# A change to a kernel

A Trainium2 kernel in raw Bass. Each change is traced through the code before it is run; then its result is given, and at the end why.

## The inputs

The reference program's inputs, by name, type and shape:

~~~text
x: float32 [4, 512, 512]
ctx_1024: float32 [4, 512, 256]
L0_xattn_in_proj_w: float32 [512, 256]
L0_xattn_conv_w: float32 [512, 4]
L0_xattn_conv_b: float32 [512]
L0_xattn_x_proj_w: float32 [48, 512]
L0_xattn_dt_proj_w: float32 [512, 16]
L0_xattn_dt_proj_b: float32 [512]
L0_xattn_A_log: float32 [512, 16]
L0_xattn_D: float32 [512]
L0_ffn_w_gate: float32 [2048, 512]
L0_ffn_w_up: float32 [2048, 512]
L0_ffn_w_down: float32 [512, 2048]
~~~

## The kernel

This version passes the check below. Parts that the changes do not touch are left out, as marked.

~~~python
from contextlib import ExitStack
import numpy as np
import concourse.bass as bass
from concourse import mybir
P = 128
BATCH, SEQ, DIM = 4, 512, 512
CTX = 256
CHAN = 512
NST = 16
TAPS = 4
RANK = 16
HID = 2048
EPS = 1e-5
L = 256
HALVES = SEQ // L
UNITS = BATCH * HALVES
ET = CHAN // P
# ... lines 18 to 45 stand in the diff
        wdt = sb("wdt", [RANK, CHAN])
        cw = sb("cw", [P, ET, TAPS])
        cb = sb("cb", [P, ET])
        dtb = sb("dtb", [P, ET])
        decay = sb("decay", [P, ET, NST])
        dhalf = sb("dhalf", [P, ET])
# ... lines 52 to 54 left out
        ctxs = sb("ctxs", [P, CT, L])
        xch = sb("xch", [P, ET, DIM])
        xin = sb("xin", [P, ET, TAPS - 1 + L])
        nohead = sb("nohead", [P, ET, TAPS - 1])
        u2 = sb("u2", [P, ET, L])
        tmp = sb("tmp", [P, ET, L])
        zs = sb("zs", [P, ET, L])
        xdbl = sb("xdbl", [RANK + 2 * NST, L])
        delta = [sb(f"delta{h}", [P, ET, L]) for h in range(2)]
        du = [sb(f"du{h}", [P, ET, L]) for h in range(2)]
# ... lines 65 to 77 stand in the diff
        zr = sb("zr", [P, ET])
        znb = sb("znb", [P, ET])
        yst = sb("yst", [P, TT, 6])
# ... lines 81 to 93 stand in the diff
        x2_loaded = sem("x2_loaded")
        rows_stored = sem("rows_stored")
        bc_loaded = [sem(f"bc_loaded{i}") for i in range(2)]
        out_stored = sem("out_stored")
        consts_made = sem("consts_made")
        decay_made = sem("decay_made")
        zeros_made = sem("zeros_made")
        proj_done = sem("proj_done")
        xdbl_done = sem("xdbl_done")
# ... lines 103 to 110 stand in the diff
        uth_ready = sem("uth_ready")
        xdbl_ready = sem("xdbl_ready")
        dt_read = sem("dt_read")
        soft_step = sem("soft_step")
        z_ready = sem("z_ready")
# ... lines 116 to 121 stand in the diff
        conv_started = sem("conv_started")
        conv_step = sem("conv_step")
# ... lines 124 to 137 stand in the diff
        yg_ready = sem("yg_ready")
# ... lines 139 to 144 stand in the diff
        block = stack.enter_context(nc.Block())
        def schedule(eng, unit):
            unit(0, 0, False)
            unit(0, 1, False)
            unit(1, 0, False)
            with eng.Fori(0, BATCH - 2) as i:
# ... lines 151 to 155 left out
        def parts(u, inside, jp):
            scans = inside or u < UNITS
            prepares = inside or u < UNITS - 1
            w, q = (u - 1, jp - LAG) if jp >= LAG else (u - 2, SLOTS - LAG + jp)
            feeds = inside or 0 <= w < UNITS
            return scans, prepares, (w, q) if feeds else None
        @block.sync
        def _(sp):
            def load_ctx(u):
                wait(sp, proj_done, 2 * u)
                sp.dma_start(ctxs[:], ctx_t[bass.ds(u, 1)].rearrange("o p c t -> (o p) c t")).then_inc(ctx_loaded, 16)
            def load_xch(b):
# ... lines 168 to 173 stand in the diff
                if jp == 0:
                    sp.wait_ge(rows_stored, 16 * (u + 1))
                wait(sp, input_ready, NST * u + 2 * (jp - 1))
                wait(sp, scaled, NST * u + 2 * (jp - 1))
                src = bc_rows[bass.ds(u, 1), :, 2 * jp:2 * jp + 2, :].rearrange("o a n t -> o a (n t)")
                sp.dma_start(bc[jp % 2][:].rearrange("p a n t -> p a (n t)"),
                             src.broadcast_to([P, 2, 2 * L])).then_inc(bc_loaded[jp % 2], 16)
            def store_rows(u):
                sp.wait_ge(xdbl_ready, u + 1)
                sp.dma_start(bc_rows[bass.ds(u, 1)].rearrange("o a n t -> (o a n) t"),
                             xdbl[RANK:, :]).then_inc(rows_stored, 16)
# ... lines 185 to 203 stand in the diff
                    scans, prepares, ffn = parts(u, inside, jp)
                    if prepares and jp == 0:
                        load_ctx(u + 1)
                        if h == 1:
# ... lines 208 to 213 stand in the diff
                        if scans and (inside or u >= 2):
                            load_x2(u, h)
                    if prepares and jp == 4:
                        store_rows(u + 1)
                    if prepares and jp >= SLOTS - 2:
# ... lines 219 to 224 stand in the diff
        def _(pe):
# ... lines 226 to 232 stand in the diff
                                              win[:, c, et * P:(et + 1) * P], ctxs[:, c, :],
                                              start=(c == 0), stop=(c == CT - 1))
                    if et % 2 == 1:
                        mm.then_inc(proj_done, 1)
            def project_x(u):
                pe.wait_ge(u_ready, u + 1)
                pe.wait_ge(xin_ready, 2 * u + 1)
                for et in range(ET):
                    mm = nc.tensor.matmul(ps_misc[0][0:RANK + 2 * NST, 0:L], wx[:, et, :], u2[:, et, :],
                                          start=(et == 0), stop=(et == ET - 1))
                mm.then_inc(xdbl_done, 1)
            def project_dt(u):
                pe.wait_ge(xin_ready, 2 * u + 2)
                pe.wait_ge(xdbl_ready, u + 1)
                for et in range(ET):
                    mm = nc.tensor.matmul(ps_misc[1 - et // 2][:, (et % 2) * L:(et % 2 + 1) * L],
                                          wdt[:, et * P:(et + 1) * P], xdbl[0:RANK, :], start=True, stop=True)
                    if et % 2 == 1:
                        mm.then_inc(dt_done, 1)
# ... lines 252 to 258 stand in the diff
                                                 ident[:])
                    mm.then_inc(yt_done, 1)
            def transpose_norm(u, h):
                rows = gate[h][:].rearrange("p e t -> p (e t)").rearrange("p (t d) -> p t d", t=TT)
                for t in range(TT):
                    pe.wait_ge(xh_ready, 2 * u + t + 1)
                    for k in range(DT):
# ... lines 266 to 298 stand in the diff
            project_dt(0)
            pe.wait_ge(consts_made, 4)
            def unit(b, h, inside):
                u = HALVES * b + h
# ... lines 303 to 314 stand in the diff
                        project_in(u + 1)
                    if prepares and jp == 4:
                        project_x(u + 1)
                    if prepares and jp == 5:
                        project_dt(u + 1)
# ... lines 320 to 326 stand in the diff
                wait(act, conv_step, (TAPS - 1) * u)
                nc.scalar.activation(xin[:, :, 0:TAPS - 1], xin[:, :, L:L + TAPS - 1] if h else nohead[:],
                                     ACT.Copy).then_inc(head_ready, 1)
                act.wait_ge(head_ready, u + 1)
                for i in range(2):
                    act.wait_ge(proj_done, 2 * u + i + 1)
                    nc.scalar.activation(xin[:, 2 * i:2 * i + 2, TAPS - 1:],
                                         ps_misc[i][:].rearrange("p (e t) -> p e t", e=2), ACT.Copy).then_inc(xin_ready, 1)
            def start_conv(u):
                act.wait_ge(xin_ready, 2 * (u + 1))
                wait(act, xdbl_done, u)
                wait(act, du_ready, u)
                wait(act, acc_started, u)
                for et in range(ET):
                    a = nc.scalar.activation(u2[:, et, :], xin[:, et, 0:L], ACT.Identity, scale=cw[:, et, 0:1],
                                             bias=cb[:, et:et + 1])
                a.then_inc(conv_started, 1)
            def tanh_u(u):
                act.wait_ge(conv_step, (TAPS - 1) * (u + 1))
                wait(act, delta_ready, u)
                nc.scalar.activation(tmp[:], u2[:], ACT.Tanh, scale=0.5).then_inc(uth_ready, 1)
            def norm_z(u, h, b):
                act.wait_ge(znb_ready, b + 1)
                wait(act, zgate_ready, u)
                for et in range(ET):
                    a = nc.scalar.activation(zs[:, et, :], xch[:, et, h * L:(h + 1) * L], ACT.Identity,
                                             scale=zr[:, et:et + 1], bias=znb[:, et:et + 1])
                a.then_inc(z_ready, 1)
            def tanh_z(u):
                act.wait_ge(z_ready, u + 1)
                act.wait_ge(u_ready, u + 1)
                nc.scalar.activation(tmp[:], zs[:], ACT.Tanh, scale=0.5).then_inc(zth_ready, 1)
            def take_rows(u):
                act.wait_ge(xdbl_done, u + 1)
                wait(act, rows_stored, 16 * u)
                wait(act, dt_done, 2 * u)
                nc.scalar.activation(xdbl[:], ps_misc[0][0:RANK + 2 * NST, 0:L], ACT.Copy, scale=0.5).then_inc(xdbl_ready, 1)
            def soften(u, h):
                act.wait_ge(zgate_ready, u + 1)
                for et in range(ET):
                    if et % 2 == 0:
                        act.wait_ge(dt_done, 2 * u + et // 2 + 1)
                    src = ps_misc[1 - et // 2][:, (et % 2) * L:(et % 2 + 1) * L]
                    nc.scalar.activation(delta[h][:, et, :], src, ACT.Relu, bias=dtb[:, et:et + 1])
                    a = nc.scalar.activation(tmp[:, et, :], src, ACT.Abs, bias=dtb[:, et:et + 1])
                    if et % 2 == 1:
                        a.then_inc(dt_read, 1)
                act.wait_ge(dt_read, 2 * (u + 1))
                nc.scalar.activation(tmp[:], tmp[:], ACT.Exp, scale=-1.0).then_inc(soft_step, 1)
                act.wait_ge(soft_step, 2 * u + 1)
                nc.scalar.activation(tmp[:], tmp[:], ACT.Ln, bias=1.0).then_inc(soft_step, 1)
            def start_acc(u, h):
                act.wait_ge(u_ready, u + 1)
                wait(act, yg_ready, u - 1)
                for et in range(ET):
                    a = nc.scalar.activation(acc[h][:, et, :], u2[:, et, :], ACT.Copy, scale=dhalf[:, et:et + 1])
                a.then_inc(acc_started, 1)
# ... lines 384 to 399 stand in the diff
                rows = gate[h][:].rearrange("p e t -> p (e t)").rearrange("p (t d) -> p t d", t=TT)
                for t in range(TT):
# ... lines 402 to 411 stand in the diff
            act.wait_ge(decay_made, 1)
            nc.scalar.activation(decay[:], decay[:], ACT.Copy, scale=-1.0).then_inc(decay_made, 1)
            nc.scalar.activation(dhalf[:], dhalf[:], ACT.Copy, scale=0.5).then_inc(decay_made, 1)
            act.wait_ge(zeros_made, 3)
            act.wait_ge(decay_made, 3)
# ... lines 417 to 436 stand in the diff
                        decays(u + 1, 1 - h, 0)
                    if jp == 0 and (inside or 0 < u <= UNITS):
                        norm_y(u - 1, 1 - h)
                    if jp == LAG - 1 and (inside or 0 < u <= UNITS):
                        take_norm(u - 1)
                    if prepares:
# ... lines 443 to 457 left out
        def _(pool):
            def rstd_z(b):
                pool.wait_ge(stats_step, 2 * (b + 1))
                wait(pool, z_ready, HALVES * b)
                nc.gpsimd.tensor_tensor(zr[:], zmv[:, :, 1], epsilon[:], ALU.add).then_inc(rstd_step, 1)
                pool.wait_ge(rstd_step, 2 * b + 1)
                nc.gpsimd.tensor_tensor(zr[:], zr[:], neghalf[:], ALU.pow).then_inc(rstd_step, 1)
            def rstd_y(u):
                pool.wait_ge(ystats_step, 2 * (u + 1))
                wait(pool, xh_ready, 2 * u)
# ... lines 468 to 482 stand in the diff
            pool.wait_ge(consts_made, 3)
            pool.affine_select(out=ident[:], in_=ident[:], compare_op=ALU.not_equal, fill=1.0, base=0,
# ... lines 485 to 490 stand in the diff
                    scans, prepares, ffn = parts(u, inside, jp)
                    if jp == 0 and (inside or 0 < u <= UNITS):
# ... lines 493 to 500 stand in the diff
        @block.vector
        def _(dve):
            def stats_z(b):
                dve.wait_ge(xch_loaded, 16 * (b + 1))
                wait(dve, znb_ready, b)
                for et in range(ET):
                    i = nc.vector.bn_stats(zst[:, et, :], xch[:, et, :])
# ... lines 508 to 510 left out
                for et in range(ET):
                    i = nc.vector.bn_aggr(zmv[:, et, :], zst[:, et, :])
                i.then_inc(stats_step, 1)
            def shift_z(b):
                dve.wait_ge(rstd_step, 2 * (b + 1))
                nc.vector.scalar_tensor_tensor(znb[:], zmv[:, :, 0], -1.0, zr[:], ALU.mult, ALU.mult).then_inc(znb_ready, 1)
            def convolve(u, taps):
                for tap in taps:
# ... lines 519 to 522 left out
                    for et in range(ET):
                        i = nc.vector.scalar_tensor_tensor(u2[:, et, :], xin[:, et, tap:tap + L], cw[:, et, tap:tap + 1],
                                                           u2[:, et, :], ALU.mult, ALU.add)
                    i.then_inc(conv_step, 1)
            def silu_u(u):
                dve.wait_ge(uth_ready, u + 1)
                nc.vector.scalar_tensor_tensor(u2[:], tmp[:], 1.0, u2[:], ALU.add, ALU.mult).then_inc(u_ready, 1)
            def silu_z(u, h):
                dve.wait_ge(zth_ready, u + 1)
                wait(dve, xht_done, 2 * (u - 1))
                nc.vector.scalar_tensor_tensor(gate[h][:], tmp[:], 1.0, zs[:], ALU.add, ALU.mult).then_inc(zgate_ready, 1)
            def step_u(u, h):
                dve.wait_ge(soft_step, 2 * (u + 1))
# ... lines 536 to 574 stand in the diff
                dve.wait_ge(x2_loaded, 16 * (u + 1))
                for t in range(TT):
                    dve.wait_ge(yt_done, 2 * u + t + 1)
                    nc.vector.tensor_tensor(x2[h][:, t, :], ps_misc[t][:], x2[h][:, t, :], ALU.add).then_inc(x2_ready, 1)
                for t in range(TT):
                    dve.wait_ge(x2_ready, 2 * u + t + 1)
                    i = nc.vector.bn_stats(yst[:, t, :], x2[h][:, t, :])
                i.then_inc(ystats_step, 1)
                dve.wait_ge(ystats_step, 2 * u + 1)
                wait(dve, ynb_ready, u)
                nc.vector.memset(waiter[:], 0.0)
                for t in range(TT):
                    i = nc.vector.bn_aggr(ymv[:, t, :], yst[:, t, :])
                i.then_inc(ystats_step, 1)
# ... lines 589 to 611 stand in the diff
            convolve(0, range(1, TAPS))
# ... lines 613 to 659 stand in the diff
def program(nc, shapes):
    ins = [nc.dram_tensor(f"in_{name}", shape, F32, kind="ExternalInput").ap() for name, shape in shapes]
    out = nc.dram_tensor("out_0", (BATCH, SEQ, DIM), F32, kind="ExternalOutput").ap()
    build(nc, *ins, out)
def kernel(x, ctx_1024, L0_xattn_in_proj_w, L0_xattn_conv_w, L0_xattn_conv_b, L0_xattn_x_proj_w, L0_xattn_dt_proj_w,
           L0_xattn_dt_proj_b, L0_xattn_A_log, L0_xattn_D, L0_ffn_w_gate, L0_ffn_w_up, L0_ffn_w_down):
    import concourse.bacc as bacc
    from concourse.bass_utils import run_bass_kernel_spmd
    def tiled(a):
# ... lines 669 to 674 stand in the diff
        "w_in": tiled(np.asarray(L0_xattn_in_proj_w).T),
        "conv_w": tiled(L0_xattn_conv_w),
        "conv_b": tiled(L0_xattn_conv_b),
        "w_x": tiled(np.asarray(L0_xattn_x_proj_w).T),
        "w_dt": np.asarray(L0_xattn_dt_proj_w).T,
# ... lines 680 to 687 stand in the diff
    nc = bacc.Bacc("TRN2", target_bir_lowering=False, num_devices=1, dynamic_dma_scratch_size=2048)
    program(nc, [(name, a.shape) for name, a in arrays.items()])
    r = run_bass_kernel_spmd(nc, [{f"in_{name}": a for name, a in arrays.items()}], core_ids=[0])
    return np.asarray(r.results[0]["out_0"])
~~~

## The check

Each version is built for the chip and then run in the instruction-level simulator with its race detector on. The run must end, and the outputs must be finite and agree with the reference within bounds. A version can fail by a data race, a semaphore race, a deadlock, NaN or inf, wrong values, a read of memory that it has not written, or a refusal by the build. The simulator fills memory that was never written with NaN and refuses most reads of bytes that still belong to an earlier tile. The race detector takes semaphore waits and drains, with what follows from them, as order. Queue order serves between TensorE's matmuls and transposes, except in the row-tile case below; on another engine it does not order a compute instruction's write after an earlier compute instruction's read, whatever the distance. It also counts as data races, when nothing orders them, two engines on one PSUM bank and 32-partition quadrant, reads included; two matmuls from different row tiles of one tiling mode into one bank and quadrant; and two Pool instructions in which different Q7 cores both read or both write the same 16 partitions, the cores being counted from each operand's start partition. A wait on an engine's compute instruction covers its earlier compute instructions. Most reads of SBUF or PSUM bytes last written under another tensor's name are refused, padding included.

## Change 1, to the kernel above

~~~diff
--- before.py
+++ after.py
@@ -18,28 +18,32 @@
 CT = CTX // P
 DT = DIM // P
 TT = L // P
+HT = HID // P
 SLOTS = 8
 LAG = 2
 XBUF = 4
-PAD = L + 1
+GU = 2 * DT * P
+EARLY = 8
 F32 = mybir.dt.float32
+F32R = mybir.dt.float32r
 ALU = mybir.AluOpType
 ACT = mybir.ActivationFunctionType
 def wait(eng, sem, count):
     if not isinstance(count, int) or count > 0:
         eng.wait_ge(sem, count)
-def build(nc, ctx_t, x, w_in, conv_w, conv_b, w_x, w_dt, dt_b, a_log, d_skip, w_gate, w_up, w_down, out):
+def build(nc, ctx_t, x, w_in, conv_w, conv_b, w_x, w_dt, dt_b, a_log, d_skip, w_gu, w_down, out):
     x_chan = x.rearrange("b (e p) t -> b p e t", p=P)
     x_tok = x.rearrange("b (h t p) d -> (b h) p t d", p=P, t=TT)
     out_tok = out.rearrange("b (h t p) d -> (b h) p t d", p=P, t=TT)
+    low_parts = nc.dram_tensor("low_parts", (HT, P, GU), F32, kind="Internal").ap()
     bc_rows = nc.dram_tensor("bc_rows", (UNITS, 2, NST, L), F32, kind="Internal").ap()
     with ExitStack() as stack:
-        def sb(name, shape):
-            return stack.enter_context(nc.sbuf_tensor(name, shape, F32))
+        def sb(name, shape, dtype=F32):
+            return stack.enter_context(nc.sbuf_tensor(name, shape, dtype))
         def sem(name):
             return stack.enter_context(nc.semaphore(name))
-        wg = sb("wg", [P, DT, HID])
-        wu = sb("wu", [P, DT, HID])
+        whigh = sb("whigh", [P, HT, GU], F32R)
+        wlow = [sb(f"wlow{i}", [P, GU], F32R) for i in range(2)]
         wd = sb("wd", [P, HID // P, DIM])
         win = sb("win", [P, CT, CHAN])
         wx = sb("wx", [P, ET, RANK + 2 * NST])
@@ -65,13 +69,16 @@
         gate = [sb(f"gate{h}", [P, ET, L]) for h in range(2)]
         acc = [sb(f"acc{h}", [P, ET, L]) for h in range(2)]
         x2 = [sb(f"x2{h}", [P, TT, DIM]) for h in range(2)]
-        da = [sb(f"da{i}", [P, ET, PAD]) for i in range(2)]
-        st = [sb(f"st{i}", [P, ET, PAD]) for i in range(XBUF)]
-        carry = sb("carry", [P, NST, ET])
+        st = [sb(f"st{i}", [P, ET, L]) for i in range(XBUF)]
+        pair = sb("pair", [P, ET, L])
+        carry = sb("carry", [P, ET, NST])
+        first = sb("first", [P, ET, NST])
+        passed = sb("passed", [P, ET, NST])
         bc = [sb(f"bc{i}", [P, 2, 2, L]) for i in range(2)]
-        xht = sb("xht", [P, DT, L])
-        th = [sb(f"th{i}", [P, 2 * L]) for i in range(2)]
-        gu = [sb(f"gu{i}", [P, 2 * L]) for i in range(2)]
+        xhigh = sb("xhigh", [P, DT, L], F32R)
+        xlow = sb("xlow", [P, DT, L], F32R)
+        th = [sb(f"th{i}", [P, L]) for i in range(2)]
+        gu = [sb(f"gu{i}", [P, L]) for i in range(2)]
         waiter = sb("waiter", [P, 1])
         zst = sb("zst", [P, ET, 6])
         zmv = sb("zmv", [P, ET, 2])
@@ -81,13 +88,16 @@
         ymv = sb("ymv", [P, TT, 2])
         yr = sb("yr", [P, TT])
         ynb = sb("ynb", [P, TT])
-        ps_gate = [stack.enter_context(nc.psum_tensor(f"ps_gate{i}", [P, 2 * L], F32)) for i in range(2)]
-        ps_up = [stack.enter_context(nc.psum_tensor(f"ps_up{i}", [P, 2 * L], F32)) for i in range(2)]
+        ps_gu = [stack.enter_context(nc.psum_tensor(f"ps_gu{i}", [P, 2 * L], F32)) for i in range(2)]
+        ps_da = [stack.enter_context(nc.psum_tensor(f"ps_da{i}", [P, 2, L], F32)) for i in range(2)]
         ps_down = [stack.enter_context(nc.psum_tensor(f"ps_down{i}", [P, DIM], F32)) for i in range(TT)]
         ps_misc = [stack.enter_context(nc.psum_tensor(f"ps_misc{i}", [P, 2 * L], F32)) for i in range(2)]
         small_loaded = sem("small_loaded")
-        wg_loaded = sem("wg_loaded")
-        wu_loaded = sem("wu_loaded")
+        raw_loaded = [sem(f"raw_loaded{i}") for i in range(2)]
+        high_made = sem("high_made")
+        low_made = sem("low_made")
+        low_stored = [sem(f"low_stored{i}") for i in range(2)]
+        wlow_loaded = [sem(f"wlow_loaded{i}") for i in range(2)]
         wd_loaded = sem("wd_loaded")
         ctx_loaded = sem("ctx_loaded")
         xch_loaded = sem("xch_loaded")
@@ -103,8 +113,7 @@
         dt_done = sem("dt_done")
         yt_done = sem("yt_done")
         xht_done = sem("xht_done")
-        gate_done = sem("gate_done")
-        up_done = sem("up_done")
+        gateup_done = sem("gateup_done")
         down_done = sem("down_done")
         xin_ready = sem("xin_ready")
         head_ready = sem("head_ready")
@@ -116,6 +125,7 @@
         zth_ready = sem("zth_ready")
         acc_started = sem("acc_started")
         decays_ready = sem("decays_ready")
+        first_ready = sem("first_ready")
         xh_ready = sem("xh_ready")
         xht_ready = sem("xht_ready")
         tanh_ready = sem("tanh_ready")
@@ -124,14 +134,17 @@
         rstd_step = sem("rstd_step")
         yrstd_step = sem("yrstd_step")
         scaled = sem("scaled")
+        paired = sem("paired")
         u_ready = sem("u_ready")
         delta_ready = sem("delta_ready")
         du_ready = sem("du_ready")
         stats_step = sem("stats_step")
         znb_ready = sem("znb_ready")
         zgate_ready = sem("zgate_ready")
+        first_made = sem("first_made")
+        passed_on = sem("passed_on")
+        input_ready = sem("input_ready")
         seeded = sem("seeded")
-        input_ready = sem("input_ready")
         scanned = sem("scanned")
         saved = sem("saved")
         added = sem("added")
@@ -139,6 +152,7 @@
         x2_ready = sem("x2_ready")
         ystats_step = sem("ystats_step")
         ynb_ready = sem("ynb_ready")
+        xlow_ready = sem("xlow_ready")
         silu_ready = sem("silu_ready")
         gu_ready = sem("gu_ready")
         out_ready = sem("out_ready")
@@ -168,6 +182,8 @@
                 wait(sp, z_ready, HALVES * b)
                 sp.dma_start(xch[:], x_chan[bass.ds(b, 1)].rearrange("o p e t -> (o p) e t")).then_inc(xch_loaded, 16)
             def load_x2(u, h):
+                if isinstance(u, int) and u < 2:
+                    sp.wait_ge(low_made, HT)
                 wait(sp, out_stored, 16 * (u - 1))
                 sp.dma_start(x2[h][:], x_tok[bass.ds(u, 1)].rearrange("o p t d -> (o p) t d")).then_inc(x2_loaded, 16)
             def load_bc(u, jp):
@@ -185,19 +201,24 @@
             def store_out(w, h):
                 sp.wait_ge(out_ready, 2 * (w + 1))
                 sp.dma_start(out_tok[bass.ds(w, 1)].rearrange("o p t d -> (o p) t d"), x2[h][:]).then_inc(out_stored, 16)
+            def load_raw(tile):
+                wait(sp, low_made, tile - 1)
+                sp.dma_start(x2[tile % 2][:].rearrange("p t d -> p (t d)"), w_gu[tile]).then_inc(raw_loaded[tile % 2], 16)
+            def store_low(tile):
+                sp.wait_ge(low_made, tile + 1)
+                sp.dma_start(low_parts[tile], wlow[tile % 2][:].bitcast(F32)).then_inc(low_stored[tile % 2], 16)
             load_ctx(0)
             for dst, src in ((win, w_in), (cw, conv_w), (cb, conv_b), (dtb, dt_b), (decay, a_log), (dhalf, d_skip),
                              (wx, w_x), (wdt, w_dt)):
                 sp.dma_start(dst[:], src).then_inc(small_loaded, 16)
             load_xch(0)
+            for tile in range(EARLY):
+                load_raw(tile)
+                if tile >= 2:
+                    store_low(tile - 2)
             store_rows(0)
             load_bc(0, 0)
             load_bc(0, 1)
-            load_x2(0, 0)
-            load_x2(1, 1)
-            sp.dma_start(wg[:], w_gate).then_inc(wg_loaded, 16)
-            sp.dma_start(wu[:], w_up).then_inc(wu_loaded, 16)
-            sp.dma_start(wd[:], w_down).then_inc(wd_loaded, 16)
             def unit(b, h, inside):
                 u = HALVES * b + h
                 for jp in range(SLOTS):
@@ -208,6 +229,22 @@
                             load_xch(b + 1)
                     if scans and jp < SLOTS - 2:
                         load_bc(u, jp + 2)
+                    if not inside and u == 0:
+                        share = (HT - EARLY) // SLOTS
+                        for tile in range(EARLY + jp * share, EARLY + (jp + 1) * share):
+                            load_raw(tile)
+                            store_low(tile - 2)
+                        some = slice(jp * HT // SLOTS, (jp + 1) * HT // SLOTS)
+                        sp.dma_start(wd[:, some, :], w_down[:, some, :]).then_inc(wd_loaded, 16)
+                        if jp == SLOTS - 1:
+                            store_low(HT - 2)
+                            store_low(HT - 1)
+                            load_x2(0, 0)
+                            load_x2(1, 1)
+                            for i in range(2):
+                                sp.wait_ge(low_stored[0], 16 * HT // 2)
+                                sp.wait_ge(low_stored[1], 16 * HT // 2)
+                                sp.dma_start(wlow[i][:].bitcast(F32), low_parts[i]).then_inc(wlow_loaded[i], 16)
                     if ffn and ffn[1] == 1:
                         if inside or u >= 2:
                             store_out(u - 2, h)
@@ -219,6 +256,8 @@
                         load_bc(u + 1, jp - (SLOTS - 2))
             schedule(sp, unit)
             store_out(UNITS - 1, (UNITS - 1) % 2)
+            for i in range(2):
+                sp.wait_ge(low_stored[i], 16 * HT // 2)
             sp.wait_ge(rows_stored, 16 * UNITS)
             sp.wait_ge(out_stored, 16 * UNITS)
         @block.tensor
@@ -226,7 +265,7 @@
             def project_in(u):
                 pe.wait_ge(ctx_loaded, 16 * (u + 1))
                 wait(pe, dt_read, 2 * u)
-                wait(pe, xht_ready, 2 * (u - 1))
+                wait(pe, xlow_ready, 2 * (u - 1))
                 for et in range(ET):
                     for c in range(CT):
                         mm = nc.tensor.matmul(ps_misc[et // 2][:, (et % 2) * L:(et % 2 + 1) * L],
@@ -252,7 +291,7 @@
             def transpose_y(u, h, prepared):
                 pe.wait_ge(yg_ready, u + 1)
                 pe.wait_ge(dt_read, 2 * (u + 2) if prepared else 2 * (u + 1))
-                wait(pe, xht_ready, 2 * u)
+                wait(pe, xlow_ready, 2 * u)
                 for t in range(TT):
                     for et in range(ET):
                         mm = nc.tensor.transpose(ps_misc[t][:, et * P:(et + 1) * P], gate[h][:, et, t * P:(t + 1) * P],
@@ -266,33 +305,34 @@
                         mm = nc.tensor.transpose(ps_misc[t][:, k * P:(k + 1) * P], rows[:, t, k * P:(k + 1) * P],
                                                  ident[:])
                     mm.then_inc(xht_done, 1)
-            def down(w, q):
-                p = SLOTS * w + q
-                pe.wait_ge(gu_ready, p + 1)
-                if q == 0:
+            def down(w, tile):
+                g = HT * w + tile
+                pe.wait_ge(gu_ready, g + 1)
+                if tile == 0:
                     wait(pe, out_ready, 2 * w)
                 for t in range(TT):
-                    for j in range(2):
-                        mm = nc.tensor.matmul(ps_down[t][:], gu[q % 2][:, j * L + t * P:j * L + (t + 1) * P],
-                                              wd[:, 2 * q + j, :], start=(q == 0 and j == 0),
-                                              stop=(q == SLOTS - 1 and j == 1))
+                    mm = nc.tensor.matmul(ps_down[t][:], gu[tile % 2][:, t * P:(t + 1) * P], wd[:, tile, :],
+                                          start=(tile == 0), stop=(tile == HT - 1))
                 mm.then_inc(down_done, 1)
-            def feed(w, q, first):
-                p = SLOTS * w + q
-                if q == 0:
-                    if not first:
-                        down(w - 1, SLOTS - 1)
-                    pe.wait_ge(xht_ready, 2 * (w + 1))
-                for ps, weights, free, done in ((ps_gate, wg, silu_ready, gate_done), (ps_up, wu, gu_ready, up_done)):
-                    wait(pe, free, p - 1)
-                    for j in range(2):
-                        tile = 2 * q + j
-                        for k in range(DT):
-                            mm = nc.tensor.matmul(ps[q % 2][:, j * L:(j + 1) * L], weights[:, k, tile * P:(tile + 1) * P],
-                                                  xht[:, k, :], start=(k == 0), stop=(k == DT - 1))
-                    mm.then_inc(done, 1)
-                if q > 0:
-                    down(w, q - 1)
+            def feed(w, tile, begins):
+                g = HT * w + tile
+                if tile == 0:
+                    if not begins:
+                        down(w - 1, HT - 1)
+                    pe.wait_ge(xlow_ready, 2 * (w + 1))
+                wait(pe, gu_ready, g - 1)
+                pe.wait_ge(wlow_loaded[tile % 2], 16 * (HT // 2 * w + tile // 2 + 1))
+                for i in range(2):
+                    for k in range(DT):
+                        cols = slice((i * DT + k) * P, (i * DT + k + 1) * P)
+                        products = ((whigh[:, tile, cols], xhigh), (whigh[:, tile, cols], xlow),
+                                    (wlow[tile % 2][:, cols], xhigh))
+                        for m, (weights, rows) in enumerate(products):
+                            mm = nc.tensor.matmul(ps_gu[tile % 2][:, i * L:(i + 1) * L], weights, rows[:, k, :],
+                                                  start=(k == 0 and m == 0), stop=(k == DT - 1 and m == 2))
+                mm.then_inc(gateup_done, 1)
+                if tile > 0:
+                    down(w, tile - 1)
             pe.wait_ge(small_loaded, 16 * 8)
             project_in(0)
             project_x(0)
@@ -303,12 +343,13 @@
                 for jp in range(SLOTS):
                     scans, prepares, ffn = parts(u, inside, jp)
                     if ffn:
-                        first = not inside and ffn[0] == 0
-                        if first and ffn[1] == 0:
-                            pe.wait_ge(wg_loaded, 16)
-                            pe.wait_ge(wu_loaded, 16)
-                            pe.wait_ge(wd_loaded, 16)
-                        feed(ffn[0], ffn[1], first)
+                        w, q = ffn
+                        begins = not inside and w == 0
+                        if begins and q == 0:
+                            pe.wait_ge(high_made, HT)
+                            pe.wait_ge(wd_loaded, 16 * SLOTS)
+                        feed(w, 2 * q, begins)
+                        feed(w, 2 * q + 1, begins)
                     if jp == LAG - 1 and (inside or 0 < u <= UNITS):
                         transpose_norm(u - 1, 1 - h)
                     if prepares and jp == 2:
@@ -320,7 +361,7 @@
                 if scans:
                     transpose_y(u, h, prepares)
             schedule(pe, unit)
-            down(UNITS - 1, SLOTS - 1)
+            down(UNITS - 1, HT - 1)
         @block.scalar
         def _(act):
             def take_in(u, h):
@@ -384,16 +425,27 @@
             def decays(u, h, n):
                 if n == 0:
                     act.wait_ge(delta_ready, u + 1)
-                wait(act, scanned, NST * u + n - 1)
-                for et in range(ET):
-                    a = nc.scalar.activation(da[n % 2][:, et, 1:], delta[h][:, et, :], ACT.Exp,
-                                             scale=decay[:, et, n:n + 1])
-                a.then_inc(decays_ready, 1)
-            def tanh_gate(w, q):
-                p = SLOTS * w + q
-                act.wait_ge(gate_done, p + 1)
-                wait(act, gu_ready, p - 1)
-                nc.scalar.activation(th[q % 2][:], ps_gate[q % 2][:], ACT.Tanh, scale=0.5).then_inc(tanh_ready, 1)
+                for i in range(2):
+                    wait(act, scanned, 2 * (NST * u + n - 1) + i + 1)
+                    for e in range(2):
+                        et = 2 * i + e
+                        a = nc.scalar.activation(ps_da[i][:, e, 1:], delta[h][:, et, 1:], ACT.Exp,
+                                                 scale=decay[:, et, n:n + 1])
+                    a.then_inc(decays_ready, 1)
+            def first_decays(b):
+                act.wait_ge(first_made, b + 1)
+                nc.scalar.activation(first[:], first[:], ACT.Exp).then_inc(first_ready, 1)
+            def split_high(tile):
+                act.wait_ge(raw_loaded[tile % 2], 16 * (tile // 2 + 1))
+                nc.scalar.activation(whigh[:, tile, :], x2[tile % 2][:].rearrange("p t d -> p (t d)"), ACT.Copy
+                                     ).then_inc(high_made, 1)
+            def tanh_gate(w, tile, more):
+                g = HT * w + tile
+                act.wait_ge(gateup_done, g + 1)
+                if more:
+                    act.dma_start(wlow[tile % 2][:].bitcast(F32), low_parts[(tile + 2) % HT]).then_inc(wlow_loaded[tile % 2], 16)
+                wait(act, gu_ready, g - 1)
+                nc.scalar.activation(th[tile % 2][:], ps_gu[tile % 2][:, 0:L], ACT.Tanh, scale=0.5).then_inc(tanh_ready, 1)
             def norm_y(u, h):
                 act.wait_ge(ynb_ready, u + 1)
                 act.wait_ge(yt_done, 2 * (u + 1))
@@ -402,10 +454,10 @@
                     nc.scalar.activation(rows[:, t, :], x2[h][:, t, :], ACT.Identity, scale=yr[:, t:t + 1],
                                          bias=ynb[:, t:t + 1]).then_inc(xh_ready, 1)
             def take_norm(u):
-                wait(act, up_done, SLOTS * u)
+                wait(act, gateup_done, HT * u)
                 for t in range(TT):
                     act.wait_ge(xht_done, 2 * u + t + 1)
-                    nc.scalar.activation(xht[:, :, t * P:(t + 1) * P],
+                    nc.scalar.activation(xhigh[:, :, t * P:(t + 1) * P],
                                          ps_misc[t][:].rearrange("p (k l) -> p k l", k=DT), ACT.Copy).then_inc(xht_ready, 1)
             act.wait_ge(small_loaded, 16 * 8)
             nc.scalar.activation(decay[:], decay[:], ACT.Exp).then_inc(decay_made, 1)
@@ -417,20 +469,37 @@
             take_in(0, 0)
             start_conv(0)
             norm_z(0, 0, 0)
+            split_high(0)
+            split_high(1)
             tanh_u(0)
+            split_high(2)
             tanh_z(0)
+            split_high(3)
             take_rows(0)
+            split_high(4)
             soften(0, 0)
+            split_high(5)
             start_acc(0, 0)
             decays(0, 0, 0)
+            split_high(6)
+            split_high(7)
             def unit(b, h, inside):
                 u = HALVES * b + h
                 for jp in range(SLOTS):
                     scans, prepares, ffn = parts(u, inside, jp)
+                    if ffn:
+                        w, q = ffn
+                        tanh_gate(w, 2 * q, inside or w < UNITS - 1 or q < SLOTS - 1)
                     if scans:
                         decays(u, h, 2 * jp + 1)
+                    if not inside and u == 0:
+                        share = (HT - EARLY) // SLOTS
+                        for tile in range(EARLY + jp * share, EARLY + (jp + 1) * share):
+                            split_high(tile)
                     if ffn:
-                        tanh_gate(*ffn)
+                        tanh_gate(w, 2 * q + 1, inside or w < UNITS - 1 or q < SLOTS - 1)
+                    if prepares and h == 0 and jp == SLOTS - 1:
+                        first_decays(b)
                     if scans and jp < SLOTS - 1:
                         decays(u, h, 2 * jp + 2)
                     elif prepares and jp == SLOTS - 1:
@@ -468,15 +537,26 @@
                 nc.gpsimd.tensor_tensor(yr[:], ymv[:, :, 1], epsilon[:, 0:TT], ALU.add).then_inc(yrstd_step, 1)
                 pool.wait_ge(yrstd_step, 2 * u + 1)
                 nc.gpsimd.tensor_tensor(yr[:], yr[:], neghalf[:, 0:TT], ALU.pow).then_inc(yrstd_step, 1)
+            def split_low(tile):
+                pool.wait_ge(raw_loaded[tile % 2], 16 * (tile // 2 + 1))
+                pool.wait_ge(high_made, tile + 1)
+                wait(pool, low_stored[tile % 2], 16 * (tile // 2))
+                nc.gpsimd.tensor_tensor(wlow[tile % 2][:], x2[tile % 2][:].rearrange("p t d -> p (t d)"),
+                                        whigh[:, tile, :].bitcast(F32), ALU.subtract).then_inc(low_made, 1)
             def scale(u, h, b, n):
                 if n % 2 == 0:
                     pool.wait_ge(bc_loaded[n // 2 % 2], 16 * (SLOTS // 2 * u + n // 4 + 1))
-                pool.wait_ge(scanned, NST * u + n + 1)
+                pool.wait_ge(scanned, 2 * (NST * u + n + 1))
                 if h == 0:
                     pool.wait_ge(saved, NST * b + n + 1)
-                s = st[n % XBUF][:, :, 1:]
-                nc.gpsimd.tensor_tensor(s, s, bc[n // 2 % 2][:, 1, n % 2:n % 2 + 1, :].broadcast_to([P, ET, L]),
+                s = st[n % XBUF]
+                nc.gpsimd.tensor_tensor(s[:], s[:], bc[n // 2 % 2][:, 1, n % 2:n % 2 + 1, :].broadcast_to([P, ET, L]),
                                         ALU.mult).then_inc(scaled, 1)
+            def add_pair(u, jp):
+                pool.wait_ge(scaled, NST * u + 2 * jp + 2)
+                wait(pool, added, SLOTS * u + jp)
+                nc.gpsimd.tensor_tensor(pair[:], st[2 * jp % XBUF][:], st[(2 * jp + 1) % XBUF][:], ALU.add
+                                        ).then_inc(paired, 1)
             pool.memset(neghalf[:], -0.5).then_inc(consts_made, 1)
             pool.memset(epsilon[:], EPS).then_inc(consts_made, 1)
             pool.memset(ident[:], 0.0).then_inc(consts_made, 1)
@@ -485,6 +565,8 @@
                                pattern=[[-1, P]], channel_multiplier=1).then_inc(consts_made, 1)
             pool.wait_ge(small_loaded, 16 * 8)
             rstd_z(0)
+            for tile in range(EARLY):
+                split_low(tile)
             def unit(b, h, inside):
                 u = HALVES * b + h
                 for jp in range(SLOTS):
@@ -493,8 +575,12 @@
                         rstd_y(u - 1)
                     if scans:
                         scale(u, h, b, 2 * jp)
-                    if scans:
                         scale(u, h, b, 2 * jp + 1)
+                        add_pair(u, jp)
+                    if not inside and u == 0:
+                        share = (HT - EARLY) // SLOTS
+                        for tile in range(EARLY + jp * share, EARLY + (jp + 1) * share):
+                            split_low(tile)
                     if prepares and jp == 2 and h == 1:
                         rstd_z(b + 1)
             schedule(pool, unit)
@@ -536,39 +622,48 @@
                 nc.vector.tensor_tensor(delta[h][:], delta[h][:], tmp[:], ALU.add).then_inc(delta_ready, 1)
                 dve.wait_ge(delta_ready, u + 1)
                 nc.vector.scalar_tensor_tensor(du[h][:], delta[h][:], 0.5, u2[:], ALU.mult, ALU.mult).then_inc(du_ready, 1)
-            def feed_state(u, h, n):
+            def make_first(b):
+                for et in range(ET):
+                    i = nc.vector.tensor_scalar(first[:, et, :], decay[:, et, :], delta[1][:, et, 0:1], None, ALU.mult)
+                i.then_inc(first_made, 1)
+            def pass_on(b):
+                dve.wait_ge(first_ready, b + 1)
+                dve.wait_ge(saved, NST * (b + 1))
+                nc.vector.tensor_tensor(passed[:], carry[:], first[:], ALU.mult).then_inc(passed_on, 1)
+            def feed_state(u, h, b, n):
                 s = st[n % XBUF]
-                wait(dve, added, NST * u + n - XBUF + 1)
-                if h == 0:
-                    nc.vector.memset(s[:, :, 0], 0.0).then_inc(seeded, 1)
-                else:
-                    nc.vector.tensor_copy(s[:, :, 0], carry[:, n, :]).then_inc(seeded, 1)
                 if n == 0:
                     dve.wait_ge(du_ready, u + 1)
                 if n % 2 == 0:
                     dve.wait_ge(bc_loaded[n // 2 % 2], 16 * (SLOTS // 2 * u + n // 4 + 1))
-                nc.vector.tensor_tensor(s[:, :, 1:], du[h][:],
-                                        bc[n // 2 % 2][:, 0, n % 2:n % 2 + 1, :].broadcast_to([P, ET, L]),
+                    wait(dve, paired, SLOTS * u + n // 2 - 1)
+                nc.vector.tensor_tensor(s[:], du[h][:], bc[n // 2 % 2][:, 0, n % 2:n % 2 + 1, :].broadcast_to([P, ET, L]),
                                         ALU.mult).then_inc(input_ready, 1)
+            def seed(u, b, n):
+                s = st[n % XBUF]
+                dve.wait_ge(input_ready, NST * u + n + 1)
+                dve.wait_ge(passed_on, b + 1)
+                nc.vector.tensor_tensor(s[:, :, 0], s[:, :, 0], passed[:, :, n], ALU.add).then_inc(seeded, 1)
             def scan(u, h, b, n):
-                s = st[n % XBUF]
-                flat = s[:].rearrange("p e t -> p (e t)")
-                dve.wait_ge(decays_ready, NST * u + n + 1)
-                dve.wait_ge(seeded, NST * u + n + 1)
                 dve.wait_ge(input_ready, NST * u + n + 1)
-                nc.vector.tensor_tensor_scan(flat, da[n % 2][:].rearrange("p e t -> p (e t)"), flat, 0.0,
-                                             ALU.mult, ALU.add).then_inc(scanned, 1)
-                if h == 0:
-                    dve.wait_ge(scanned, NST * u + n + 1)
-                    nc.vector.tensor_copy(carry[:, n, :], s[:, :, L]).then_inc(saved, 1)
-            def add(u, h, n):
-                if n == 0:
+                if h == 1:
+                    dve.wait_ge(seeded, NST * b + n + 1)
+                for i in range(2):
+                    flat = st[n % XBUF][:, 2 * i:2 * i + 2, :].rearrange("p e t -> p (e t)")
+                    dve.wait_ge(decays_ready, 2 * (NST * u + n) + i + 1)
+                    nc.vector.tensor_tensor_scan(flat, ps_da[i][:].rearrange("p e t -> p (e t)"), flat, 0.0,
+                                                 ALU.mult, ALU.add).then_inc(scanned, 1)
+            def save(u, b, n):
+                dve.wait_ge(scanned, 2 * (NST * u + n + 1))
+                nc.vector.tensor_copy(carry[:, :, n], st[n % XBUF][:, :, L - 1]).then_inc(saved, 1)
+            def add(u, h, jp):
+                if jp == 0:
                     dve.wait_ge(acc_started, u + 1)
-                dve.wait_ge(scaled, NST * u + n + 1)
-                wait(dve, added, NST * u + n)
-                nc.vector.tensor_tensor(acc[h][:], acc[h][:], st[n % XBUF][:, :, 1:], ALU.add).then_inc(added, 1)
+                dve.wait_ge(paired, SLOTS * u + jp + 1)
+                wait(dve, added, SLOTS * u + jp)
+                nc.vector.tensor_tensor(acc[h][:], acc[h][:], pair[:], ALU.add).then_inc(added, 1)
             def gate_y(u, h):
-                dve.wait_ge(added, NST * (u + 1))
+                dve.wait_ge(added, SLOTS * (u + 1))
                 dve.wait_ge(zgate_ready, u + 1)
                 nc.vector.scalar_tensor_tensor(gate[h][:], acc[h][:], 0.5, gate[h][:], ALU.mult, ALU.mult).then_inc(yg_ready, 1)
             def add_y(u, h):
@@ -589,23 +684,32 @@
             def shift_y(u):
                 dve.wait_ge(yrstd_step, 2 * (u + 1))
                 nc.vector.scalar_tensor_tensor(ynb[:], ymv[:, :, 0], -1.0, yr[:], ALU.mult, ALU.mult).then_inc(ynb_ready, 1)
-            def swiglu(w, q):
-                p = SLOTS * w + q
-                dve.wait_ge(tanh_ready, p + 1)
-                nc.vector.scalar_tensor_tensor(th[q % 2][:], th[q % 2][:], 1.0, ps_gate[q % 2][:], ALU.add, ALU.mult
-                                               ).then_inc(silu_ready, 1)
-                dve.wait_ge(silu_ready, p + 1)
-                dve.wait_ge(up_done, p + 1)
-                wait(dve, down_done, p - 1)
-                nc.vector.tensor_tensor(gu[q % 2][:], th[q % 2][:], ps_up[q % 2][:], ALU.mult).then_inc(gu_ready, 1)
+            def take_low(u):
+                for t in range(TT):
+                    dve.wait_ge(xht_ready, 2 * u + t + 1)
+                    nc.vector.tensor_tensor(xlow[:, :, t * P:(t + 1) * P],
+                                            ps_misc[t][:].rearrange("p (k l) -> p k l", k=DT),
+                                            xhigh[:, :, t * P:(t + 1) * P].bitcast(F32), ALU.subtract
+                                            ).then_inc(xlow_ready, 1)
+            def silu_gate(w, tile):
+                g = HT * w + tile
+                dve.wait_ge(tanh_ready, g + 1)
+                nc.vector.scalar_tensor_tensor(th[tile % 2][:], th[tile % 2][:], 1.0, ps_gu[tile % 2][:, 0:L],
+                                               ALU.add, ALU.mult).then_inc(silu_ready, 1)
+            def times_up(w, tile):
+                g = HT * w + tile
+                dve.wait_ge(silu_ready, g + 1)
+                wait(dve, down_done, g - 1)
+                nc.vector.tensor_tensor(gu[tile % 2][:], th[tile % 2][:], ps_gu[tile % 2][:, L:2 * L], ALU.mult
+                                        ).then_inc(gu_ready, 1)
             def finish(w, h):
-                dve.wait_ge(down_done, SLOTS * (w + 1))
+                dve.wait_ge(down_done, HT * (w + 1))
                 for t in range(TT):
                     nc.vector.scalar_tensor_tensor(x2[h][:, t, :], ps_down[t][:], 0.5, x2[h][:, t, :], ALU.mult, ALU.add
                                                    ).then_inc(out_ready, 1)
             nc.vector.memset(nohead[:], 0.0).then_inc(zeros_made, 1)
-            for buffer in da:
-                nc.vector.memset(buffer[:, :, 0], 0.0).then_inc(zeros_made, 1)
+            for bank in ps_da:
+                nc.vector.memset(bank[:, :, 0], 0.0).then_inc(zeros_made, 1)
             stats_z(0)
             shift_z(0)
             dve.wait_ge(small_loaded, 16 * 8)
@@ -613,47 +717,55 @@
             silu_u(0)
             silu_z(0, 0)
             step_u(0, 0)
-            feed_state(0, 0, 0)
             def unit(b, h, inside):
                 u = HALVES * b + h
                 for jp in range(SLOTS):
                     scans, prepares, ffn = parts(u, inside, jp)
+                    if jp == 0 and h == 1 and scans:
+                        pass_on(b)
                     for n in (2 * jp, 2 * jp + 1):
                         if scans:
-                            if n < NST - 1:
-                                feed_state(u, h, n + 1)
-                            scan(u, h, b, n)
-                            if n >= 2:
-                                add(u, h, n - 2)
+                            feed_state(u, h, b, n)
+                        if ffn:
+                            w, tile = ffn[0], 2 * ffn[1] + n % 2
+                            silu_gate(w, tile)
+                        if scans and h == 1:
+                            seed(u, b, n)
+                        if ffn:
+                            times_up(w, tile)
+                        if n == 4 and (inside or u >= 2) and ffn:
+                            finish(u - 2, h)
                         if n == 0 and (inside or 0 < u <= UNITS):
                             add_y(u - 1, 1 - h)
+                        if scans:
+                            scan(u, h, b, n)
                         if n == 1 and (inside or 0 < u <= UNITS):
                             shift_y(u - 1)
+                        if n == 2 * LAG - 1 and (inside or 0 < u <= UNITS):
+                            take_low(u - 1)
                         if prepares and n == 6:
                             convolve(u + 1, [1])
                         if prepares and n == 7:
                             convolve(u + 1, [2, 3])
                         if prepares and n == 8:
                             silu_u(u + 1)
-                    if prepares and h == 1:
-                        if jp == 1:
+                        if scans and h == 0:
+                            save(u, b, n)
+                    if scans and jp > 0:
+                        add(u, h, jp - 1)
+                    if prepares:
+                        if jp == 1 and h == 1:
                             stats_z(b + 1)
-                        if jp == 2:
+                        if jp == 2 and h == 1:
                             shift_z(b + 1)
-                    if ffn:
-                        swiglu(*ffn)
-                        if ffn[1] == 0 and (inside or u >= 2):
-                            finish(u - 2, h)
-                    if prepares:
                         if jp == 4:
                             silu_z(u + 1, 1 - h)
                         if jp == 6:
                             step_u(u + 1, 1 - h)
+                            if h == 0:
+                                make_first(b)
                 if scans:
-                    add(u, h, NST - 2)
-                    if prepares:
-                        feed_state(u + 1, 1 - h, 0)
-                    add(u, h, NST - 1)
+                    add(u, h, SLOTS - 1)
                     gate_y(u, h)
             schedule(dve, unit)
             finish(UNITS - 1, (UNITS - 1) % 2)
@@ -669,6 +781,7 @@
         a = np.asarray(a)
         return a.reshape(-1, P, *a.shape[1:]).swapaxes(0, 1)
     ctx = np.asarray(ctx_1024).reshape(UNITS, L, CT, P).transpose(0, 3, 2, 1)
+    gate_up = np.stack([np.asarray(L0_ffn_w_gate), np.asarray(L0_ffn_w_up)]).reshape(2, HT, P, DT, P)
     arrays = {
         "ctx": ctx,
         "x": np.asarray(x),
@@ -680,8 +793,7 @@
         "dt_b": tiled(L0_xattn_dt_proj_b),
         "a_log": tiled(L0_xattn_A_log),
         "d_skip": tiled(L0_xattn_D),
-        "w_gate": tiled(np.asarray(L0_ffn_w_gate).T),
-        "w_up": tiled(np.asarray(L0_ffn_w_up).T),
+        "w_gu": gate_up.transpose(1, 4, 0, 3, 2).reshape(HT, P, GU),
         "w_down": tiled(np.asarray(L0_ffn_w_down).T),
     }
     arrays = {name: np.ascontiguousarray(a) for name, a in arrays.items()}
~~~

### Trace

1. The hunks in order:
- Constants: HT=16, GU=1024, EARLY=8, PAD gone; `w_gu` replaces two weights; `low_parts` in DRAM.
- SBUF: `whigh`, `wlow` (F32R) replace `wg`, `wu`; `da` goes; `st` is L wide; `pair`, `first`, `passed`, `xhigh`, `xlow` are new; `th`, `gu` are halved.
- PSUM: `ps_gu` and `ps_da` replace `ps_gate` and `ps_up`.
- Semaphores: raw/high/low/wlow, gateup, first, paired, passed_on, xlow.
- SP: weight staging through `x2`. PE: three-product feed. ACT: decays into PSUM, splits, `wlow` reloads. Pool: `split_low`, `add_pair`. DVE: seed, split scan, `take_low`, split swiglu. Host: `gate_up` layout.

2. Space, bytes per partition. whigh 65536, wlow 8192, wd 32768, win 4096, wx 768, wdt 2048, five small constants 368: 113776. Ctxs to xdbl, 25736 with about 544 for the unseen lines 52-54 (assumed ident and two small constants): about 140 KB. Then delta, du, gate, acc 32768; x2 8192; st 16384; pair 4096; carry/first/passed 768; bc 8192; xhigh/xlow 8192; th/gu 4096; statistics about 244. Total about 224990. The active size is 229376; with `dynamic_dma_scratch_size=2048` 227328 remain. The earlier version, 4512 smaller, stood at about 220480, already above 208 KiB, so the small scratch does apply. About 2.3 KB remain, less padding; the hidden lines keep this from being exact. PSUM is 2+2+2+2 = 8 banks.

3. Raw staging. Can `load_raw(2)` overwrite `x2[0]` early? It waits low_made 1, and `split_low(0)` waits `high_made, tile + 1`, so both readers of tile 0 are done. One transfer per parity is in flight, so `raw_loaded[i]` counts are unambiguous. `split_low(2)` waits low_stored[0] >= 16, which is the store of tile 0. Last: tile 15 waits low_stored[1] >= 112, seven stores, tiles 1 to 13.

4. Startup deadlock? SP runs load_raw 0..7 before `store_rows(0)`. `load_raw(7)` needs low_made 6, hence split_high(5), which ACT reaches after `soften(0, 0)`. Soften needs zgate and dt_done; those rest on take_rows, project_dt and silu_z, none of which needs bc rows. split_low(7) needs store 5, issued in the same SP pass. split_low(8) needs store 6, which SP issues in slot 0 after `load_bc(u, 2)`; that waits scaled 2, and Pool has done both scales before split_low(8). No cycle.

5. Slot 4 of unit 0: SP issues load_raw(12), then `store_rows(1)` waits xdbl_ready 2. If ACT ran take_rows(1) only in slot 5, split_high(13) would stand ahead of it and need a load SP has not issued: a cycle. ACT's lines 443 to 457 are left out. PE does project_x in slot 4 and DVE silu_u at n=8, so slot 4 is possible for take_rows. Undecided on printed lines, and no failure follows from them.

6. Slot 7: stores 14 and 15 need low_made 16, from Pool slot 7, which needs scan 15; its bc was loaded earlier. Then load_x2 waits low_made HT. SP waits both low_stored at 128 before reading `low_parts`, so DRAM read-after-write is ordered.

7. `wlow` reload. ACT issues tile+2 after `gateup_done, g + 1`, so PE has finished reading that buffer. PE wants 16*(8w + tile//2 + 1): tile 0 of w=0 gives 16 from SP; tile 2 gives 32 from ACT; tile 0 of w=1 gives 144, the reload issued at tile 14 of w=0. One transfer per buffer at a time, with SP's and ACT's increments chained through PE. The last two tiles skip it through `more`. The bitcast to F32 avoids a casting DMA, which the Trainium skill's DMA page gives to SWDGE only.

8. `ps_da`: does ACT write while DVE scans the bank? For n, half i waits scanned 2*(NST*u+n-1)+i+1, exactly the same half of n-1. DVE waits decays_ready 2*(NST*u+n)+i+1. Column 0 is zeroed before ACT's `zeros_made, 3` and never rewritten (`1:`), so each et restarts the scan. The Trainium skill's PSUM page makes bank by quadrant the unit of collision; the two halves are separate banks.

9. `ps_gu`: gate and up share a bank. start on i=1 clears bits, but the i=0 group is complete by then. PE feed g waits gu_ready g-1, so times_up of g-2 has read. ACT tanh precedes DVE through tanh_ready. Each DVE op has a single PSUM input: ps_gu, ps_da or ps_misc. wd parts total 128 = 16*SLOTS.

10. State path. h=1: `pass_on` waits first_ready b+1 and saved 16(b+1); passed = carry*exp(decay*delta[1] at t=0), which seed adds to column 0. That equals the lost decay at the half border. Same-engine rewrites: make_first over `first` follows DVE's passed_on wait in seed; pass_on over `passed` follows the seeded waits in scan; save over `carry` follows passed_on. make_first runs after step_u's wait on delta_ready.

11. `st` reuse: n=4 waits paired 8u+1, covering st0 and st1; n=0 of the next unit waits 8u-1, pair 6, holding st0; n=2 waits 8u. Pool's scale waits `saved` when h=0. `pair` waits added 8u+jp; add(jp-1) comes at the end of DVE slot jp, and feed_state asks only for pair jp-2. No cycle.

12. FFN cycle at slot 2: PE down(u-2,15) needs gu from n=3; feed(u-1,0) needs xlow_ready, from take_low at n=3 after scan 3, which lets ACT's decays(4) pass before take_norm. down(u-1,0) waits out_ready, from finish at n=4 right after times_up. tanh for tile 1 needs gateup_done, incremented ahead of that down. Closed. Counts at the borders: down_done 16w-1 for tile 0 is tile 14 of w-1.

13. `xhigh` rewrite waits gateup_done HT*u, all reads of w=u-1; PE had waited xlow_ready, so DVE's read is done too. `ps_misc` writers now wait xlow_ready, covering ACT and DVE readers; `xht_ready` at t orders the two on each bank.

14. Layout: transpose(1,4,0,3,2) gives [tile, dim-in-k, gate/up, k, hidden], matching cols (i*DT+k)*P. `w_gu[tile]` is [128, 1024], like x2 flattened. high*high + high*low + low*high drops only a tiny term, if F32R writes round. Whether the builder accepts a matmul operand last written through an F32 bitcast is something the Trainium skill does not say.

15. Weighing: no fault follows from the printed lines. The riskiest access is the in-place scan against `ps_da` being refilled, closed by `wait(act, scanned, 2 * (NST * u + n - 1) + i + 1)`. What is left is tight space, the unseen take_rows slot and the F32R bitcast. The expected result is a pass.

Verdict before the run: it passes the check (chance of passing: 77 in 100).

### Result

The version failed with a semaphore race.

~~~text
SemaphoreRace: DVE (I-6641) waits for semaphore $112 x2_loaded >= 16, which can be met by SP (I-164) (incremented it to 16) and also by SP (I-166) (incremented it to 32): on hardware the wait may pass after either.
~~~

## Trying a fix

The message says that DVE's wait for x2_loaded >= 16 can be met by SP's I-164, which brings the count to 16, or by I-166, which brings it to 32. That is `dve.wait_ge(x2_loaded, 16 * (u + 1))` in `add_y` with u = 0. The change set `load_x2(0, 0)` and `load_x2(1, 1)` side by side in slot 7 of unit 0. Both wait only for low_made HT; `out_stored` asks nothing of u < 2. So completions of the second load may fill the count while `x2[0]` is still landing. To cure it on this semaphore, the second load can follow either that wait or the first load's increment. A wait on SP for 16 gives the latter; waiting for DVE would hold up SP's reloads. Later loads follow the preceding `finish`; `raw_loaded`, `low_stored` and `wlow_loaded` are chained through their readers.

~~~diff
--- before.py
+++ after.py
@@ -241,4 +241,5 @@
                             store_low(HT - 1)
                             load_x2(0, 0)
+                            sp.wait_ge(x2_loaded, 16)
                             load_x2(1, 1)
                             for i in range(2):
~~~

The increment to 32 now comes after the full 16 of the first load, so only that load can meet the wait for 16. No cycle arises: SP waits for a transfer it has already issued, whose own waits are met. No buffer or count changes. What remains is a fault that the early stop hid, in the F32R products, the `wlow` reloads or the steady loop; their printed waits appear closed. Chance of passing: 77 in 100.

The patched version passed the check.

The pass confirms that the missing order was between the two first loads; the patched version was not run on a chip. The patch cures the fault. It gives up their overlap and holds both first `wlow` loads and `load_bc(1, 1)` until `x2[0]` has landed. Moving the wait and `load_x2(1, 1)` behind the `wlow` loads would spare those two; no run tested that.

## Why change 1 failed

The Trainium skill's DMA page decides it: the engines of a DMA finish independently, so two transfers in flight on one semaphore can fill a count between them. A chip may then add into `x2[0]` before its load has landed, so it can be harmed.

Before the change the pair stood unseparated in the prologue, and DVE later waited on `bc_loaded` transfers queued behind it. That this satisfied the checker is likely, not run; the page says that completion is not first-in, first-out per issuing engine.

The trace in hindsight. Step 6 touched the place and passed on: "Then load_x2 waits low_made HT". It checked when the loads may overwrite `x2`, not how many transfers share the semaphore of their reader. Steps 3 and 7 applied exactly that test to `raw_loaded` and `wlow_loaded` ("One transfer per parity is in flight"), but not to the moved `load_x2` lines. The printed code sufficed to find the fault.

Step 2 has a wrong subtotal: ctxs to xdbl is 27744 bytes, or 28288 with its assumed 544, not 25736. Its total of about 224990 still holds. Step 9's list of the DVE's PSUM inputs leaves out `ps_down`, which `finish` reads; that each operation has only one such input still holds.

Step 15 named the wrong riskiest access; the `ps_da` refill it chose is closed by the quoted line.

To carry over. When a change moves DMA loads, recheck their completion semaphore as for a new one: if two transfers can be in flight on it and a consumer waits for the first count only, the count does not say which landed.
